# A change to a kernel

A Trainium2 kernel in raw Bass. Each change is traced through the code before it is run; then its result is given, and at the end why.

## The inputs

From the reference program:

~~~python
kernel_name = 'mk_adaln_ffn_d4_seqx_r8_b45e89'
~~~

The reference program's inputs, by name, type and shape:

~~~text
x: float32 [4, 256, 256]
fside_BxSxS_0: float32 [4, 256, 256]
cond_512: float32 [4, 64]
L0_cond_w: float32 [256]
L0_cond_u: float32 [256]
L0_ffn_gate_w: float32 [32, 256]
L0_ffn_gate_bias: float32 [32]
L0_ffn_fc1_w: float32 [128, 256]
L0_ffn_fc2_w: float32 [256, 128]
L0_ffn_w1: float32 [32, 128, 128]
L0_ffn_w2: float32 [32, 128, 128]
L0_ffn_shared_up_w: float32 [512, 256]
L0_ffn_shared_down_w: float32 [256, 512]
L1_cond_w: float32 [256]
L1_cond_u: float32 [256]
L1_ffn_W1: float32 [1024, 256]
L1_ffn_B1: float32 [1024]
L1_ffn_W2: float32 [256, 1024]
L1_ffn_B2: float32 [256]
L2_cond_w: float32 [256]
L2_cond_u: float32 [256]
L2_ffn_gate_weight: float32 [8, 256]
L2_ffn_gate_up_proj: float32 [8, 1024, 256]
L2_ffn_down_proj: float32 [8, 256, 512]
L3_cond_w: float32 [256]
L3_cond_u: float32 [256]
L3_ffn_w1: float32 [1024, 256]
L3_ffn_w2: float32 [1024, 256]
L3_ffn_w3: float32 [256, 1024]
~~~

## The kernel

This version passes the check below. Parts that the changes do not touch are left out, as marked.

~~~python
from contextlib import ExitStack
import concourse.bass as bass
from concourse import mybir
F32 = mybir.dt.float32
F32R = mybir.dt.float32r
BF16 = mybir.dt.bfloat16
ALU = mybir.AluOpType
ACT = mybir.ActivationFunctionType
AX = mybir.AxisListType
P = 128
B, S, C = 4, 256, 256
TOK = B * S
NT = TOK // P
KC = C // P
NBLK = B * KC
HALF = TOK // 2
TH = NT // 2
LAT = INTER = 128
E0, G0 = 32, 4
EG = E0 // G0
SH = 512
HID = 1024
E2, I2 = 8, 512
ROUND = 12582912.0
Q = 127.0
ROUTED_SCALE = 2.5
def wait(eng, sem, value):
    if not isinstance(value, int) or value > 0:
        eng.wait_ge(sem, value)
def build(nc, x_d, kt_d, te_d, w_d, u_d, sm_d, gbias_d, down_d, fc2_d, w1_d, w2_d,
          q1_d, q1b_d, q2_d, q2b_d, rt_d, gu_d, dn_d, t1_d, t2_d, t3_d, out_d):
    with ExitStack() as ctx:
        sems = {}
        def sem(name):
            if name not in sems:
                sems[name] = ctx.enter_context(nc.semaphore(name))
            return sems[name]
# ... lines 38 to 50 left out
        GT = sb("GT", [P, 2, NBLK, S])
# ... lines 52 to 71 left out
        st = sb("st", [P, 12, NT])
# ... lines 73 to 115 left out
        xp = sb("xp", [P, 2, HID])
        gl = sb("gl", [P, 2, HID])
# ... lines 118 to 130 left out
        bank = [ctx.enter_context(nc.psum_tensor(f"bank{i}", [P, 512], F32)) for i in range(8)]
        def one(ap, spec, **kw):
            return ap.rearrange(spec, **kw)
        DONE = [NBLK, 3 * NBLK, 3 * NBLK, 4 * NBLK]
        block = ctx.enter_context(nc.Block())
        @block.sync
        def _(sp):
            for b in range(B):
                sp.dma_start(kT[:, 2 * b:2 * b + 2, :], kt_d[:, 2 * b:2 * b + 2, :]).then_inc(sem(f"kT_in{b}"), 16)
                if b == 0:
                    for dst, src in ((te, te_d), (wl, w_d), (ul, u_d)):
                        sp.dma_start(dst[:], src).then_inc(sem("small_in"), 16)
            for s in range(2):
                sp.dma_start(x[:, TH * s:TH * s + TH, :], x_d[:, TH * s:TH * s + TH, :]).then_inc(sem(f"x_in{s}"), 16)
            sp.dma_start(sm_raw[:], sm_d).then_inc(sem("sm_in"), 16)
            sp.dma_start(gbias[:], gbias_d).then_inc(sem("gbias_in"), 16)
            sp.dma_start(downw[:], down_d).then_inc(sem("down_in"), 16)
            sp.dma_start(fc2w[:], fc2_d).then_inc(sem("fc2_in"), 16)
            for dst, src in ((q1raw, q1_d), (q2raw, q2_d)):
                sp.dma_start(dst[:], src).then_inc(sem("q_in"), 16)
            for dst, src in ((b1bc, q1b_d), (b2bc, q2b_d)):
                sp.dma_start(dst[:], src).then_inc(sem("qb_in"), 16)
            def expert_weights(i, o):
                eg = 2 * i + o
                wait(sp, sem("w1_split"), eg - 1)
                sp.dma_start(w1raw[:, o, :], w1_d[:, eg, :]).then_inc(sem(f"w1_in{o}"), 16)
                wait(sp, sem("y_done"), 8 * eg - 8)
                sp.dma_start(w2raw[:, o, :, :], w2_d[:, eg, :, :]).then_inc(sem(f"w2_in{o}"), 16)
            expert_weights(0, 0)
            expert_weights(0, 1)
            with sp.Fori(1, EG // 2) as i:
                expert_weights(i, 0)
                expert_weights(i, 1)
            sp.wait_ge(sem("x1_ready"), 4)
            sp.dma_start(rtraw[:], rt_d).then_inc(sem("rt_in"), 16)
            def glu_weights(e):
                wait(sp, sem("gu_split"), e)
                sp.dma_start(guraw[:], gu_d[bass.ds(e, 1), :, :, :].rearrange("o p k n -> p (o k) n")
                             ).then_inc(sem("gu_in"), 16)
                wait(sp, sem("dn_split"), e)
                sp.dma_start(dnraw[:], dn_d[bass.ds(e, 1), :, :, :].rearrange("o p k n -> p (o k) n")
                             ).then_inc(sem("dn_in"), 16)
            glu_weights(0)
            sp.wait_ge(sem("x2_ready"), NT)
            for m, src in enumerate((t1_d, t2_d, t3_d)):
                wait(sp, sem("t_quant"), m)
                sp.dma_start(traw[:], src).then_inc(sem("t_in"), 16)
            with sp.Fori(1, E2) as e:
                glu_weights(e)
            for t in range(NT):
                sp.wait_ge(sem("x4_ready"), t + 1)
                sp.dma_start(out_d[:, t, :], x[:, t, :]).then_inc(sem("out_done"), 16)
            sp.wait_ge(sem("out_done"), 16 * NT)
        @block.gpsimd
        def _(pool):
            def wait_alone(name, value):
                wait(pool, sem(name), value)
                if not isinstance(value, int):
                    pool.sem_inc(sem("pool_waited"), 1)
            pool.memset(ident[:], 0.0).then_inc(sem("consts"), 1)
# ... lines 191 to 197 left out
            for low, n in ((low4, G0), (low8, E2)):
                pool.affine_select(out=low[:], in_=low[:], compare_op=ALU.is_gt, fill=0.0, base=0,
                                   pattern=[[1, n], [-1, n]], channel_multiplier=0).then_inc(sem("low_ready"), 1)
            def wkv_sums(n, blk, p):
                wait_alone("eu_ready", n + 1)
                pool.tensor_tensor(eu[:, p, 0, :], eu[:, p, 1, :], kT[:, blk, :], ALU.mult).then_inc(sem("euv_ready"), 1)
                wait_alone("scan_ready", n + 1)
                pool.tensor_tensor(fw[:, p, :, :], fw[:, p, :, :], bw[:, p, :, :], ALU.add).then_inc(sem("both_ready"), 1)
                wait_alone("euv_ready", n + 1)
                wait_alone("both_ready", n + 1)
                pool.tensor_tensor(fw[:, p, :, :], fw[:, p, :, :], eu[:, p, :, :], ALU.add).then_inc(sem("sums_ready"), 1)
# ... lines 209 to 220 left out
            def expert_steps(i, last):
                for o in range(4):
                    q = 4 * i + o
                    wkv_sums(NBLK + q, 2 * i + o // 2, o % 2)
                    if o % 2 and not last:
                        split_w1(i + 1, o // 2)
# ... lines 227 to 239 left out
            for t in range(NT):
                pool.wait_ge(sem("sig_ready"), 2 + t // TH + 1)
                pool.tensor_tensor(x[:, t, :], x[:, t, :], b2bc[:], ALU.add).then_inc(sem("xb_ready"), 1)
            def split_glu(e):
                wait_alone("gu_in", 16 * (e + 1))
                wait_alone("gu_done", 8 * e)
                for k in range(KC):
                    pool.tensor_scalar(guhi[:, k, :], guraw[:, k, :], 1.0, 0.0, ALU.mult, ALU.add).then_inc(sem("gu_high"), 1)
                for k in range(KC):
                    wait_alone("gu_high", 2 * e + k + 1)
                    ins = pool.tensor_tensor(gulo[:, k, :], guraw[:, k, :], guhi[:, k, :].bitcast(F32), ALU.subtract)
                ins.then_inc(sem("gu_split"), 1)
                wait_alone("dn_in", 16 * (e + 1))
                wait_alone("d_done", 8 * e)
                pool.tensor_scalar(dnhi[:], dnraw[:], 1.0, 0.0, ALU.mult, ALU.add).then_inc(sem("dn_high"), 1)
                wait_alone("dn_high", e + 1)
                pool.tensor_tensor(dnlo[:], dnraw[:], dnhi[:].bitcast(F32), ALU.subtract).then_inc(sem("dn_split"), 1)
            split_glu(0)
            for m in range(3):
                pool.wait_ge(sem("tsum_part"), m + 1)
                pool.partition_all_reduce(ws[:, 12 + m:13 + m], ws[:, 9 + m:10 + m], P,
                                          bass.bass_isa.ReduceOp.add).then_inc(sem("tsum_ready"), 1)
                pool.wait_ge(sem("tscale_ready"), m + 1)
                pool.tensor_scalar(traw[:], traw[:], ws[:, 18 + m:19 + m], ROUND, ALU.mult, ALU.add).then_inc(sem("t_step"), 1)
                pool.wait_ge(sem("t_step"), 2 * m + 1)
                pool.tensor_scalar(traw[:], traw[:], ROUND + 1.0, ROUND - 1.0, ALU.min, ALU.max).then_inc(sem("t_step"), 1)
                pool.wait_ge(sem("t_step"), 2 * m + 2)
                pool.tensor_scalar(tw[:, m, :], traw[:], -ROUND, 1.0, ALU.add, ALU.mult).then_inc(sem("t_quant"), 1)
            wkv_sums(3 * NBLK, 0, 0)
            def glu_step(e, p):
                split_glu(e)
                wkv_sums(3 * NBLK + e, e, p)
            glu_step(1, 1)
            with pool.Fori(1, E2 // 2) as i:
                glu_step(2 * i, 0)
                glu_step(2 * i + 1, 1)
            def rms_stats(mean_sq, root, absmax, out, sum_name, max_name, n, out_name):
                pool.wait_ge(sem(sum_name), n)
                pool.tensor_scalar(mean_sq, mean_sq, 1.0, 1e-6, ALU.mult, ALU.add).then_inc(sem("p3"), 1)
                p3[0] += 1
                pool.wait_ge(sem("p3"), p3[0])
                pool.tensor_tensor(root, mean_sq, half, ALU.pow).then_inc(sem("p3"), 1)
                p3[0] += 1
                pool.wait_ge(sem("p3"), p3[0])
                pool.wait_ge(sem(max_name), n)
                pool.tensor_tensor(out, absmax, root, ALU.mult).then_inc(sem(out_name), 1)
            p3 = [0]
            pool.memset(st[:, 11, :], -0.5).then_inc(sem("p3"), 1)
            p3[0] += 1
            pool.wait_ge(sem("p3"), p3[0])
# ... lines 290 to 297 left out
        def _(act):
            act.wait_ge(sem("small_in"), 48)
            act.activation(wl[:], wl[:], ACT.Exp).then_inc(sem("a0"), 1)
            act.wait_ge(sem("a0"), 1)
            act.activation(wl[:], wl[:], ACT.Exp, scale=-1.0).then_inc(sem("wl_ready"), 1)
            act.wait_ge(sem("te_sum"), 1)
            act.activation(tfb[:, 1, :], tfb[:, 0, :], ACT.Exp, scale=-1.0).then_inc(sem("te_exp"), 1)
            def wkv_exp(n, p):
                wait(act, sem("kup_ready"), n + 1)
                act.activation(eu[:, p, 1, :], eu[:, p, 1, :], ACT.Exp).then_inc(sem("eu_ready"), 1)
# ... lines 308 to 312 left out
            def sigmoid_x(l):
                for s in range(2):
                    if l == 0:
                        act.wait_ge(sem(f"x_in{s}"), 16)
                    elif l == 1:
                        act.wait_ge(sem("x1_ready"), 2 * s + 2)
                    elif l == 2:
                        act.wait_ge(sem("x2_ready"), TH * s + TH)
                    else:
                        act.wait_ge(sem("acc_ready"), 8 * (E2 - 1) + TH * s + TH)
                    act.activation(cond[:, TH * s:TH * s + TH, :], x[:, TH * s:TH * s + TH, :],
                                   ACT.Sigmoid).then_inc(sem("sig_ready"), 1)
            def cond_high(n0):
                for s in range(2):
                    for k in range(KC):
                        n = n0 + 2 * s + k
                        act.wait_ge(sem("cT_ready"), n + 1)
                        act.activation(cThi[:, k, HALF * s:HALF * s + HALF], bank[2 + n % 2][:], ACT.Copy
                                       ).then_inc(sem("cT_high"), 1)
# ... lines 332 to 344 left out
            def relu_scaled(q, o, j):
                eg = q // 2 if isinstance(q, int) else None
                t = TH * (o % 2) + j
                wait(act, sem("h0_ready"), 4 * q + j - 1)
                wait(act, sem("z_ready"), 4 * q + j + 1)
                act.wait_ge(sem("cw0_ready"), 1)
                for e in range(4):
                    ins = act.activation(rl[:, j % 2, e * P:e * P + P], bank[j][:, e * P:e * P + P], ACT.Relu,
                                         scale=cw0[:, t, bass.ds(4 * relu_scaled.eg + e, 1)])
                ins.then_inc(sem("r_ready"), 1)
            def hT_copy(q, e):
                wait(act, sem("y_done"), 4 * q + e - 1)
                wait(act, sem("t_ready"), 4 * q + e + 1)
                act.activation(hT[:, e % 2, :], bank[6 + e % 2][:], ACT.Copy).then_inc(sem("hT_ready"), 1)
            relu_scaled.eg = 0
            for j in range(4):
                relu_scaled(0, 0, j)
            def expert_steps(i, last):
                for o in range(4):
                    q = 4 * i + o
                    more = not (last and o == 3)
                    relu_scaled.eg = 2 * i + (o + 1) // 2
                    wkv_exp(NBLK + q, o % 2)
                    if more:
                        relu_scaled(q + 1, (o + 1) % 4, 0)
                        relu_scaled(q + 1, (o + 1) % 4, 1)
                    hT_copy(q, 0)
                    if more:
                        relu_scaled(q + 1, (o + 1) % 4, 2)
                    hT_copy(q, 1)
                    if more:
                        relu_scaled(q + 1, (o + 1) % 4, 3)
                    hT_copy(q, 2)
                    hT_copy(q, 3)
            expert_steps(0, False)
            with act.Fori(1, EG // 2 - 1) as i:
                expert_steps(i, False)
            expert_steps(EG // 2 - 1, True)
# ... lines 383 to 385 left out
            sigmoid_x(1)
            def l1_first(t):
                p = t % 2
                act.wait_ge(sem("q1t_ready"), t + 1)
                wait(act, sem("m1_ready"), t - 1)
                act.activation(qT[:, p, :, :], bank[4][:, 0:C], ACT.Copy, bias=-ROUND).then_inc(sem("q1T_ready"), 1)
            def l1_gelu(t):
                p = t % 2
                wait(act, sem("q2t_ready"), 2 * t - 2)
                act.wait_ge(sem("pre_ready"), t + 1)
                act.activation(gl[:, p, :], xp[:, p, :], ACT.Gelu_apprx_tanh).then_inc(sem("gelu_ready"), 1)
            def l1_second(t, tag=""):
                p = t % 2
                wait(act, sem("m2_ready" + tag), t - 1)
                for h in range(2):
                    act.wait_ge(sem("q2t_ready" + tag), 2 * t + h + 1)
                    act.activation(q2T[:, p, 4 * h:4 * h + 4, :], bank[5 + h][:], ACT.Copy, bias=-ROUND
                                   ).then_inc(sem("q2T_ready" + tag), 1)
            for t in range(-1, NT):
                if t + 1 < NT:
                    l1_first(t + 1)
                if t >= 0:
                    l1_second(t)
                if t + 1 < NT:
                    l1_gelu(t + 1)
            sigmoid_x(2)
            cond_high(4)
            act.wait_ge(sem("lsub_ready"), 1)
            act.activation(r2[:, 1, :, :], r2[:, 1, :, :], ACT.Exp).then_inc(sem("lexp_ready"), 1)
            def silu_gate(u, p):
                wait(act, sem("hh_ready"), u - 1)
                wait(act, sem("gu_done"), u + 1)
                act.activation(sl[:, p, :], bank[2 * p][:], ACT.Silu).then_inc(sem("sl_ready"), 1)
            def glu_step(e, p):
                wkv_exp(3 * NBLK + e, p)
                for j in range(8):
                    silu_gate(8 * e + j, j % 2)
            glu_step(0, 0)
            glu_step(1, 1)
            with act.Fori(1, E2 // 2) as i:
                glu_step(2 * i, 0)
                glu_step(2 * i + 1, 1)
            sigmoid_x(3)
            for t in range(NT):
                act.wait_ge(sem("cond_ready"), 12 + t // 2 + 1)
                ins = act.activation(xp[:, t // TH, C * (t % TH):C * (t % TH) + C], cond[:, t, :], ACT.Square, scale=C ** -0.5, accum_out=st[:, 4, t:t + 1])
            ins.then_inc(sem("c3_sq"), 1)
            def l3_first(t):
                p = t % 2
                act.wait_ge(sem("q1t3_ready"), t + 1)
                wait(act, sem("m13_ready"), t - 1)
                act.activation(qT[:, p, :, :], bank[4][:, 0:C], ACT.Copy, bias=-ROUND).then_inc(sem("q1T3_ready"), 1)
            def l3_silu(t):
                p = t % 2
                act.wait_ge(sem("m13_ready"), t + 1)
                wait(act, sem("h3_ready"), t - 1)
                for h in range(2):
                    ins = act.activation(xp[:, p, 512 * h:512 * h + 512], bank[h][:], ACT.Silu, scale=st[:, 9, t:t + 1])
                ins.then_inc(sem("silu3_ready"), 1)
            def l3_square(t):
                p = t % 2
                act.wait_ge(sem("h3_ready"), t + 1)
                wait(act, sem("h3_sq"), t)
                wait(act, sem("q23_ready"), t - 1)
                act.activation(junk[:], gl[:, p, :], ACT.Square, scale=HID ** -0.5, accum_out=pt[:, 4, p:p + 1]
                               ).then_inc(sem("h3_sq"), 1)
            for t in range(-1, NT):
                if t + 1 < NT:
                    l3_first(t + 1)
                if t >= 0:
                    l1_second(t, "3")
                if t + 1 < NT:
                    l3_silu(t + 1)
                    l3_square(t + 1)
        @block.vector
        def _(dve):
            count = [0]
            def chain(ins):
                count[0] += 1
                ins.then_inc(sem("dve_step"), 1)
                dve.wait_ge(sem("dve_step"), count[0])
            dve.wait_ge(sem("small_in"), 48)
            dve.tensor_reduce(tfb[:, 0, :], te[:], AX.X, ALU.add).then_inc(sem("te_sum"), 1)
            def side_exp(b):
                dve.wait_ge(sem(f"kT_in{b}"), 16)
                dve.tensor_scalar(ekk[:, 2 * b:2 * b + 2, 1, :], kT[:, 2 * b:2 * b + 2, :], 30.0, None, ALU.min
                                  ).then_inc(sem("kmin_ready"), 1)
            side_exp(0)
# ... lines 474 to 487 left out
            def col(ap, i):
                return ap[:, i:i + 1] if isinstance(i, int) else ap[:, bass.ds(i, 1)]
            def wkv_kup(n, l, blk, p):
                wait(dve, sem("sums_ready"), n - 1)
                dve.tensor_scalar(eu[:, p, 1, :], kT[:, blk, :], col(ubf, NBLK * l + blk), 30.0, ALU.add, ALU.min
                                  ).then_inc(sem("kup_ready"), 1)
                dve.tensor_copy(ekb[:, p, :, :], ekk[:, blk, :, :]).then_inc(sem("ekb_ready"), 1)
            def wkv_scan(n, l, blk, p, part):
                d = part % 2
                if part == 0:
                    wait(dve, sem("G_ready"), n - 1)
                if part < 2:
                    dve.tensor_tensor_scan(fw[:, p, d, :], col(decf, NBLK * l + blk).to_broadcast([P, S]),
                                           ekk[:, blk, d, :], 0.0, ALU.mult, ALU.add)
                else:
                    wait(dve, sem("ekb_ready"), n + 1)
                    ins = dve.tensor_tensor_scan(bw[:, p, d, S - 2::-1], ekb[:, p, d, S - 1:0:-1],
                                                 col(decf, NBLK * l + blk).to_broadcast([P, S - 1]), 0.0, ALU.add, ALU.mult)
                    if part == 3:
                        ins.then_inc(sem("scan_ready"), 1)
            def wkv_gain(n, l, blk, p):
                wait(dve, sem("sums_ready"), n + 1)
                dve.tensor_scalar(fw[:, p, 1, :], fw[:, p, 1, :], 1e-8, None, ALU.max).then_inc(sem("den_ready"), 1)
                wait(dve, sem("den_ready"), n + 1)
                dve.reciprocal(fw[:, p, 1, :], fw[:, p, 1, :]).then_inc(sem("rden_ready"), 1)
                wait(dve, sem("rden_ready"), n + 1)
                dve.scalar_tensor_tensor(out=GT[:, l % 2, blk, :], in0=fw[:, p, 0, :], scalar=col(gf, blk),
                                         in1=fw[:, p, 1, :], op0=ALU.mult, op1=ALU.mult).then_inc(sem("G_ready"), 1)
# ... lines 516 to 529 left out
            def make_cond(l):
                for b in range(B):
                    m = 4 * l + b
                    dve.wait_ge(sem("G_turned"), m + 1)
                    dve.wait_ge(sem("sig_ready"), 2 * l + b // 2 + 1)
                    dve.tensor_tensor(cond[:, 2 * b:2 * b + 2, :], bank[b % 2][:].rearrange("p (t c) -> p t c", t=2),
                                      cond[:, 2 * b:2 * b + 2, :], ALU.mult).then_inc(sem("cond_ready"), 1)
# ... lines 537 to 568 left out
            def r(i, n=NT * E0):
                return rt[:, i, 0:n]
            def g8(i, w=8):
                return rt[:, i, 0:NT * G0 * w].rearrange("p (t w) -> p t w", w=w)
# ... lines 573 to 595 left out
            def over8(i):
                return rt[:, i, 0:NT * G0].rearrange("p (t o) -> p t o", o=1).to_broadcast([P, NT * G0, 8])
# ... lines 598 to 624 left out
            def expert_h(q, o, j):
                wait(dve, sem("r_ready"), 4 * q + j + 1)
                dve.scalar_tensor_tensor(out=hx[:, o % 2, j, :], in0=bank[j][:], scalar=0.0, in1=rl[:, j % 2, :],
                                         op0=ALU.max, op1=ALU.mult).then_inc(sem("h0_ready"), 1)
# ... lines 629 to 631 left out
            def expert_steps(i, last):
                for o in range(4):
                    q = 4 * i + o
                    n, l, blk, p = NBLK + q, 1 + o % 2, 2 * i + o // 2, o % 2
                    wkv_kup(n, l, blk, p)
                    for j in range(4):
                        if j < 2:
                            wkv_scan(n, l, blk, p, 2 * j)
                            wkv_scan(n, l, blk, p, 2 * j + 1)
                        if not (last and o == 3):
                            expert_h(q + 1, o + 1, j)
                    wkv_gain(n, l, blk, p)
            expert_steps(0, False)
            with dve.Fori(1, EG // 2 - 1) as i:
                expert_steps(i, False)
            expert_steps(EG // 2 - 1, True)
            dve.wait_ge(sem("wmax_ready"), 1)
            chain(dve.reciprocal(ws[:, 4:6], ws[:, 2:4]))
            dve.tensor_scalar(ws[:, 6:8], ws[:, 4:6], Q, None, ALU.mult).then_inc(sem("wscale_ready"), 1)
            dve.wait_ge(sem("wscale_ready"), 1)
            chain(dve.tensor_scalar(ws[:, 4:6], ws[:, 2:4], 1.0 / (Q * Q), None, ALU.mult))
            for v in range(4):
                dve.wait_ge(sem("fo_ready"), v + 1)
# ... lines 655 to 661 left out
            chain(dve.tensor_scalar(st[:, 3, :], st[:, 0, :], ws[:, 4:5], None, ALU.mult))
            def quant_rows(t, scale, ready, free):
                p = t % 2
                wait(dve, sem(free), t - 1)
                dve.tensor_scalar(qf[:, p, :], cond[:, t, :], scale[:, t:t + 1], ROUND, ALU.mult, ALU.add
                                  ).then_inc(sem(ready), 1)
            def l1_pre(t):
                p = t % 2
                dve.wait_ge(sem("m1_ready"), t + 1)
                wait(dve, sem("gelu_ready"), t - 1)
                for h in range(2):
                    ins = dve.scalar_tensor_tensor(out=xp[:, p, 512 * h:512 * h + 512], in0=bank[2 * p + h][:],
                                                   scalar=st[:, 3, t:t + 1], in1=b1bc[:, 512 * h:512 * h + 512],
                                                   op0=ALU.mult, op1=ALU.add)
                ins.then_inc(sem("pre_ready"), 1)
            def l1_quant(t):
                p = t % 2
                dve.wait_ge(sem("gelu_ready"), t + 1)
                chain(dve.tensor_reduce(pt[:, 0, p:p + 1], gl[:, p, :], AX.X, ALU.max, apply_absolute_value=True))
                chain(dve.reciprocal(pt[:, 1, p:p + 1], pt[:, 0, p:p + 1]))
                dve.tensor_scalar(pt[:, 3, p:p + 1], pt[:, 0, p:p + 1], ws[:, 5:6], None, ALU.mult)
                chain(dve.tensor_scalar(pt[:, 2, p:p + 1], pt[:, 1, p:p + 1], Q, None, ALU.mult))
                dve.tensor_scalar(gl[:, p, :], gl[:, p, :], pt[:, 2, p:p + 1], ROUND, ALU.mult, ALU.add
                                  ).then_inc(sem("q2_ready"), 1)
            def l1_out(t):
                dve.wait_ge(sem("m2_ready"), t + 1)
                dve.wait_ge(sem("xb_ready"), t + 1)
                dve.scalar_tensor_tensor(out=x[:, t, :], in0=bank[7][:, 0:C], scalar=pt[:, 3, t % 2:t % 2 + 1],
                                         in1=x[:, t, :], op0=ALU.mult, op1=ALU.add).then_inc(sem("x2_ready"), 1)
            dve.wait_ge(sem("qb_in"), 32)
            quant_rows(0, st[:, 2, :], "q1_ready", "q1t_ready")
            for t in range(-1, NT + 1):
                if t + 2 < NT:
                    quant_rows(t + 2, st[:, 2, :], "q1_ready", "q1t_ready")
                if t + 1 < NT:
                    l1_pre(t + 1)
                if t >= 1:
                    l1_out(t - 1)
                if 0 <= t < NT:
                    l1_quant(t)
            make_cond(2)
            dve.wait_ge(sem("rt_in"), 16)
            chain(dve.tensor_copy(rthi[:], rtraw[:]))
            dve.tensor_tensor(rtlo[:], rtraw[:], rthi[:].bitcast(F32), ALU.subtract).then_inc(sem("rt_split"), 1)
            cond_low(4)
            lg = bank[4][:, 0:NT * E2].rearrange("p (t e) -> p t e", e=E2)
            def per_token(i):
                return r2[:, i, :, 0:1].to_broadcast([P, NT, E2])
            dve.wait_ge(sem("logit_ready"), 1)
            chain(dve.tensor_reduce(r2[:, 0, :, 0:1], lg, AX.X, ALU.max))
# ... lines 712 to 715 left out
            chain(dve.tensor_tensor(r2[:, 4, :, :], r2[:, 1, :, :], per_token(3), ALU.mult))
            sq = [r2c[:, i, :, :].rearrange("p t (g h) -> p t g h", g=E2) for i in range(2)]
            ranks(r2[:, 4, :, :], low8, E2, sq[0], sq[1], r2[:, 5, :, :])
            chain(dve.tensor_scalar(r2[:, 5, :, :], r2[:, 5, :, :], 2.0, None, ALU.is_lt))
            chain(dve.tensor_tensor(r2[:, 6, :, :], r2[:, 5, :, :], r2[:, 4, :, :], ALU.mult))
            chain(dve.tensor_reduce(r2[:, 7, :, 0:1], r2[:, 6, :, :], AX.X, ALU.add))
            chain(dve.reciprocal(r2[:, 8, :, 0:1], r2[:, 7, :, 0:1]))
            chain(dve.tensor_tensor(cw2[:], r2[:, 6, :, :], per_token(8), ALU.mult))
            for m in range(3):
                dve.wait_ge(sem("t_in"), 16 * m + 16)
                dve.tensor_reduce(ws[:, 9 + m:10 + m], traw[:], AX.X, ALU.add, apply_absolute_value=True).then_inc(sem("tsum_part"), 1)
                dve.wait_ge(sem("tsum_ready"), m + 1)
                chain(dve.tensor_scalar(ws[:, 15 + m:16 + m], ws[:, 12 + m:13 + m], 1.0 / (C * HID), 1e-5, ALU.mult, ALU.max))
                dve.reciprocal(ws[:, 18 + m:19 + m], ws[:, 15 + m:16 + m]).then_inc(sem("tscale_ready"), 1)
            def glu_h(e, s, j):
# ... lines 731 to 739 left out
            cw2f = cw2[:].rearrange("p t e -> p (t e)")
            def glu_step(e, p):
                n = 3 * NBLK + e
                wkv_kup(n, 3, e, p)
                for s in range(2):
                    for j in range(4):
                        glu_h(e, s, j)
                        if j % 2:
                            wkv_scan(n, 3, e, p, 2 * s + j // 2)
                wkv_gain(n, 3, e, p)
                for t in range(NT):
                    v = 8 * e + t
                    wait(dve, sem("d_done"), v + 1)
                    dve.scalar_tensor_tensor(out=x[:, t, :], in0=bank[4 + t % 4][:, 0:C], scalar=col(cw2f, E2 * t + e),
                                             in1=x[:, t, :], op0=ALU.mult, op1=ALU.add).then_inc(sem("acc_ready"), 1)
            glu_step(0, 0)
            glu_step(1, 1)
            with dve.Fori(1, E2 // 2) as i:
                glu_step(2 * i, 0)
                glu_step(2 * i + 1, 1)
            make_cond(3)
            dve.wait_ge(sem("cond_ready"), 16)
            dve.tensor_reduce(st[:, 6, :], cond[:], AX.X, ALU.max, apply_absolute_value=True).then_inc(sem("c3_max"), 1)
            dve.tensor_scalar(ws[:, 21:24], ws[:, 15:18], 1.0 / Q, None, ALU.mult)
            dve.wait_ge(sem("c3_stat"), 1)
            chain(dve.tensor_scalar(st[:, 7, :], st[:, 7, :], 1e-5, None, ALU.max))
            chain(dve.reciprocal(st[:, 8, :], st[:, 7, :]))
            chain(dve.tensor_tensor(st[:, 8, :], st[:, 8, :], st[:, 5, :], ALU.mult))
            dve.tensor_scalar(st[:, 8, :], st[:, 8, :], Q, None, ALU.mult)
            dve.tensor_scalar(st[:, 9, :], st[:, 7, :], ws[:, 21:22], None, ALU.mult)
            chain(dve.tensor_scalar(st[:, 10, :], st[:, 7, :], ws[:, 22:23], None, ALU.mult))
            def l3_h(t):
                p = t % 2
                dve.wait_ge(sem("silu3_ready"), t + 1)
                wait(dve, sem("q2t_ready3"), 2 * t - 2)
                for h in range(2):
                    ins = dve.scalar_tensor_tensor(out=gl[:, p, 512 * h:512 * h + 512], in0=bank[2 + h][:],
                                                   scalar=st[:, 10, t:t + 1], in1=xp[:, p, 512 * h:512 * h + 512],
                                                   op0=ALU.mult, op1=ALU.mult)
                ins.then_inc(sem("h3_ready"), 1)
            def l3_max(t):
                p = t % 2
                dve.wait_ge(sem("h3_ready"), t + 1)
                dve.tensor_reduce(pt[:, 6, p:p + 1], gl[:, p, :], AX.X, ALU.max, apply_absolute_value=True
                                  ).then_inc(sem("h3_max"), 1)
            def l3_quant(t):
                p = t % 2
                dve.wait_ge(sem("h3_stat"), t + 1)
                chain(dve.tensor_scalar(pt[:, 0, p:p + 1], pt[:, 7, p:p + 1], 1e-5, None, ALU.max))
                chain(dve.reciprocal(pt[:, 1, p:p + 1], pt[:, 0, p:p + 1]))
                dve.tensor_scalar(pt[:, 3, p:p + 1], pt[:, 0, p:p + 1], ws[:, 23:24], None, ALU.mult)
                chain(dve.tensor_scalar(pt[:, 2, p:p + 1], pt[:, 1, p:p + 1], pt[:, 5, p:p + 1], Q, ALU.mult, ALU.mult))
                dve.tensor_scalar(gl[:, p, :], gl[:, p, :], pt[:, 2, p:p + 1], ROUND, ALU.mult, ALU.add
                                  ).then_inc(sem("q23_ready"), 1)
            def l3_out(t):
                dve.wait_ge(sem("m2_ready3"), t + 1)
                dve.scalar_tensor_tensor(out=x[:, t, :], in0=bank[7][:, 0:C], scalar=pt[:, 3, t % 2:t % 2 + 1],
                                         in1=x[:, t, :], op0=ALU.mult, op1=ALU.add).then_inc(sem("x4_ready"), 1)
            quant_rows(0, st[:, 8, :], "q13_ready", "q1t3_ready")
            for t in range(-1, NT + 1):
                if t + 2 < NT:
                    quant_rows(t + 2, st[:, 8, :], "q13_ready", "q1t3_ready")
                if t >= 1:
                    l3_out(t - 1)
                if 0 <= t < NT:
                    l3_quant(t)
                if t + 1 < NT:
                    l3_h(t + 1)
                    l3_max(t + 1)
        @block.tensor
        def _(pe):
            def mm3(out, lhs, rhs, start, stop):
                pe.matmul(out, lhs[0], rhs[0], start=start, stop=False)
                pe.matmul(out, lhs[0], rhs[1], start=False, stop=False)
                return pe.matmul(out, lhs[1], rhs[0], start=False, stop=stop)
            def turn_gain(l):
                for b in range(B):
                    m = 4 * l + b
                    pe.wait_ge(sem("G_ready"), 2 * b + 2 if l == 0 else DONE[l])
                    wait(pe, sem("cond_ready"), m - 1)
                    for u in range(2):
                        for k in range(KC):
                            ins = pe.transpose(bank[b % 2][:, u * C + k * P:u * C + k * P + P],
                                               GT[:, l % 2, 2 * b + k, u * P:u * P + P], ident[:])
                    ins.then_inc(sem("G_turned"), 1)
# ... lines 825 to 833 left out
            def cT(k, a, b):
                return cThi[:, k, a:b], cTlo[:, k, a:b]
# ... lines 836 to 904 left out
            def expert_steps(i, last):
                for o in range(4):
                    q = 4 * i + o
                    z = (lambda j: None) if last and o == 3 else (lambda j: expert_z(q + 1, i, o + 1, j))
                    z(0)
                    z(1)
                    expert_turn(q, o, 0)
                    z(2)
                    expert_turn(q, o, 1)
                    expert_y(q, i, o, 0)
                    z(3)
                    expert_turn(q, o, 2)
                    expert_y(q, i, o, 1)
                    expert_turn(q, o, 3)
                    expert_y(q, i, o, 2)
                    expert_y(q, i, o, 3)
# ... lines 921 to 934 left out
                                        start=True, stop=True)
                    ins.then_inc(sem("fo_ready"), 1)
            turn_gain_1 = turn_gain
            pe.wait_ge(sem("x1_ready"), 2)
            turn_gain_1(1)
            pe.wait_ge(sem("q_quant"), 2)
            def first(t, tag, quant, free, quants, weights, banks):
                p = t % 2
                pe.wait_ge(sem(quant), t + 1)
                wait(pe, sem("q1T" + tag + "_ready"), t)
                for k in range(KC):
                    ins = pe.transpose(bank[4][:, k * P:k * P + P], qf[:, p, k * P:k * P + P], ident[:])
                ins.then_inc(sem("q1t" + tag + "_ready"), 1)
                pe.wait_ge(sem("q1T" + tag + "_ready"), t + 1)
                wait(pe, sem(free[0]), t + free[1])
                for b, w in zip(banks(p), weights):
                    for k in range(KC):
                        ins = pe.matmul(bank[b][:], qT[:, p, k, :], w(k), start=(k == 0), stop=(k == KC - 1))
                ins.then_inc(sem("m1" + tag + "_ready"), 1)
            def second(t, tag, quant, out_ready, weight):
                p = t % 2
                pe.wait_ge(sem(quant), t + 1)
                for h in range(2):
                    wait(pe, sem("q2T_ready" + tag), 2 * t - 1 + h)
                    for j in range(4):
                        c = 4 * h + j
                        ins = pe.transpose(bank[5 + h][:, j * P:j * P + P], gl[:, p, c * P:c * P + P], ident[:])
                    ins.then_inc(sem("q2t_ready" + tag), 1)
                wait(pe, sem(out_ready), t)
                for c in range(8):
                    if c % 4 == 0:
                        pe.wait_ge(sem("q2T_ready" + tag), 2 * t + c // 4 + 1)
                    ins = pe.matmul(bank[7][:, 0:C], q2T[:, p, c, :], weight(c), start=(c == 0), stop=(c == 7))
                ins.then_inc(sem("m2_ready" + tag), 1)
            w_first = [lambda k, h=h: q1w[:, k, 512 * h:512 * h + 512] for h in range(2)]
            pe.wait_ge(sem("cond_ready"), 8)
            for t in range(-1, NT):
                if t + 1 < NT:
                    first(t + 1, "", "q1_ready", ("pre_ready", -1), None, w_first, lambda p: (2 * p, 2 * p + 1))
                if t >= 0:
                    second(t, "", "q2_ready", "x2_ready", lambda c: q2w[:, c, :])
            turn_gain(2)
            turn_cond(2, 4)
            pe.wait_ge(sem("rt_split"), 1)
            pe.wait_ge(sem("cT_low"), 8)
            for t in range(NT):
                for k in range(KC):
                    ins = mm3(bank[4][:, t * E2:t * E2 + E2], cT(k, t * P, t * P + P), (rthi[:, k, :], rtlo[:, k, :]),
                              k == 0, k == KC - 1)
            ins.then_inc(sem("logit_ready"), 1)
            def glu_step(e):
                pe.wait_ge(sem("gu_split"), e + 1)
                for s in range(2):
                    for j in range(4):
                        u, p = 8 * e + 4 * s + j, j % 2
                        wait(pe, sem("hh_ready"), u - 1)
                        for up in range(2):
                            for k in range(KC):
                                w = slice(up * I2 + j * P, up * I2 + j * P + P)
                                ins = mm3(bank[2 * p + up][:], (guhi[:, k, w], gulo[:, k, w]),
                                          cT(k, HALF * s, HALF * s + HALF), k == 0, k == KC - 1)
                        ins.then_inc(sem("gu_done"), 1)
                pe.wait_ge(sem("dn_split"), e + 1)
                for s in range(2):
                    wait(pe, sem("hlo_ready"), 8 * e + 4 * s + 4)
                    for t in range(TH):
                        v = 8 * e + 4 * s + t
                        wait(pe, sem("acc_ready"), v - 3)
                        for j in range(4):
                            ins = mm3(bank[4 + t][:, 0:C], (hhi[:, s, j, t * P:t * P + P], hlo[:, s, j, t * P:t * P + P]),
                                      (dnhi[:, j, :], dnlo[:, j, :]), j == 0, j == 3)
                        ins.then_inc(sem("d_done"), 1)
            pe.wait_ge(sem("lexp_ready"), 1)
            glu_step(0)
            with pe.Fori(1, E2) as e:
                glu_step(e)
            turn_gain(3)
            pe.wait_ge(sem("t_quant"), 3)
            pe.wait_ge(sem("cond_ready"), 16)
            w_first = [lambda k, m=m, h=h: tw[:, m, HID * k + 512 * h:HID * k + 512 * h + 512]
                       for m in range(2) for h in range(2)]
            for t in range(-1, NT):
                if t + 1 < NT:
                    first(t + 1, "3", "q13_ready", ("h3_ready", 0), None, w_first, lambda p: (0, 1, 2, 3))
                if t >= 0:
                    second(t, "3", "q23_ready", "x4_ready", lambda c: tw[:, 2, C * c:C * c + C])
def kernel(x, fside_BxSxS_0, cond_512, L0_cond_w, L0_cond_u, L0_ffn_gate_w, L0_ffn_gate_bias, L0_ffn_fc1_w,
           L0_ffn_fc2_w, L0_ffn_w1, L0_ffn_w2, L0_ffn_shared_up_w, L0_ffn_shared_down_w, L1_cond_w, L1_cond_u,
           L1_ffn_W1, L1_ffn_B1, L1_ffn_W2, L1_ffn_B2, L2_cond_w, L2_cond_u, L2_ffn_gate_weight,
           L2_ffn_gate_up_proj, L2_ffn_down_proj, L3_cond_w, L3_cond_u, L3_ffn_w1, L3_ffn_w2, L3_ffn_w3):
    import numpy as np
    import concourse.bacc as bacc
    from concourse.bass_utils import run_bass_kernel_spmd
    def rows(w, inner):
        w = np.asarray(w).T
        return w.reshape(inner // P, P, w.shape[1]).transpose(1, 0, 2)
    def spread(v):
        v = np.asarray(v).reshape(1, -1)
        return np.broadcast_to(v, (P, v.shape[1]))
    def channels(*vs):
        return np.stack([np.asarray(v).reshape(KC, P).T for v in vs], axis=1)
# ... lines 1036 to 1039 left out
    ins = {
        "x": xs.reshape(NT, P, C).transpose(1, 0, 2),
        "kt": np.asarray(fside_BxSxS_0).reshape(B, S, KC, P).transpose(3, 0, 2, 1).reshape(P, NBLK, S),
        "te": spread(cond_512).reshape(P, B, 64),
        "w": channels(L0_cond_w, L1_cond_w, L2_cond_w, L3_cond_w),
        "u": channels(L0_cond_u, L1_cond_u, L2_cond_u, L3_cond_u),
# ... lines 1046 to 1060 left out
    for name, a in ins.items():
        a = np.ascontiguousarray(a)
        arrays["in_" + name] = a
        args.append(nc.dram_tensor("in_" + name, a.shape, mybir.dt.from_np(a.dtype), kind="ExternalInput").ap())
    out = nc.dram_tensor("out_x", (P, NT, C), F32, kind="ExternalOutput").ap()
# ... lines 1066 to 1069 left out
~~~

## The check

Each version is built for the chip and then run in the instruction-level simulator with its race detector on. The run must end, and the outputs must be finite and agree with the reference within bounds. A version can fail by a data race, a semaphore race, a deadlock, NaN or inf, wrong values, a read of memory that it has not written, or a refusal by the build. The simulator fills memory that was never written with NaN and refuses most reads of bytes that still belong to an earlier tile. The race detector takes semaphore waits and drains, with what follows from them, as order. Queue order serves between TensorE's matmuls and transposes, except in the row-tile case below; on another engine it does not order a compute instruction's write after an earlier compute instruction's read, whatever the distance. It also counts as data races, when nothing orders them, two engines on one PSUM bank and 32-partition quadrant, reads included; two matmuls from different row tiles of one tiling mode into one bank and quadrant; and two Pool instructions in which different Q7 cores both read or both write the same 16 partitions, the cores being counted from each operand's start partition. A wait on an engine's compute instruction covers its earlier compute instructions. Most reads of SBUF or PSUM bytes last written under another tensor's name are refused, padding included.

## Change 1, to the kernel above

~~~diff
--- before.py
+++ after.py
@@ -175,7 +175,9 @@
             for m, src in enumerate((t1_d, t2_d, t3_d)):
                 wait(sp, sem("t_quant"), m)
                 sp.dma_start(traw[:], src).then_inc(sem("t_in"), 16)
-            with sp.Fori(1, E2) as e:
+                if m < 2:
+                    glu_weights(m + 1)
+            with sp.Fori(3, E2) as e:
                 glu_weights(e)
             for t in range(NT):
                 sp.wait_ge(sem("x4_ready"), t + 1)
@@ -255,7 +257,7 @@
                 wait_alone("dn_high", e + 1)
                 pool.tensor_tensor(dnlo[:], dnraw[:], dnhi[:].bitcast(F32), ALU.subtract).then_inc(sem("dn_split"), 1)
             split_glu(0)
-            for m in range(3):
+            def ternary(m):
                 pool.wait_ge(sem("tsum_part"), m + 1)
                 pool.partition_all_reduce(ws[:, 12 + m:13 + m], ws[:, 9 + m:10 + m], P,
                                           bass.bass_isa.ReduceOp.add).then_inc(sem("tsum_ready"), 1)
@@ -265,12 +267,15 @@
                 pool.tensor_scalar(traw[:], traw[:], ROUND + 1.0, ROUND - 1.0, ALU.min, ALU.max).then_inc(sem("t_step"), 1)
                 pool.wait_ge(sem("t_step"), 2 * m + 2)
                 pool.tensor_scalar(tw[:, m, :], traw[:], -ROUND, 1.0, ALU.add, ALU.mult).then_inc(sem("t_quant"), 1)
-            wkv_sums(3 * NBLK, 0, 0)
             def glu_step(e, p):
                 split_glu(e)
+                if isinstance(e, int) and e <= 3:
+                    ternary(e - 1)
                 wkv_sums(3 * NBLK + e, e, p)
-            glu_step(1, 1)
-            with pool.Fori(1, E2 // 2) as i:
+            wkv_sums(3 * NBLK, 0, 0)
+            for e in range(1, 4):
+                glu_step(e, e % 2)
+            with pool.Fori(2, E2 // 2) as i:
                 glu_step(2 * i, 0)
                 glu_step(2 * i + 1, 1)
             def rms_stats(mean_sq, root, absmax, out, sum_name, max_name, n, out_name):
@@ -364,11 +369,11 @@
                     q = 4 * i + o
                     more = not (last and o == 3)
                     relu_scaled.eg = 2 * i + (o + 1) // 2
-                    wkv_exp(NBLK + q, o % 2)
                     if more:
                         relu_scaled(q + 1, (o + 1) % 4, 0)
                         relu_scaled(q + 1, (o + 1) % 4, 1)
                     hT_copy(q, 0)
+                    wkv_exp(NBLK + q, o % 2)
                     if more:
                         relu_scaled(q + 1, (o + 1) % 4, 2)
                     hT_copy(q, 1)
@@ -401,13 +406,13 @@
                     act.wait_ge(sem("q2t_ready" + tag), 2 * t + h + 1)
                     act.activation(q2T[:, p, 4 * h:4 * h + 4, :], bank[5 + h][:], ACT.Copy, bias=-ROUND
                                    ).then_inc(sem("q2T_ready" + tag), 1)
-            for t in range(-1, NT):
-                if t + 1 < NT:
-                    l1_first(t + 1)
+            for t in range(-2, NT):
+                if t + 2 < NT:
+                    l1_first(t + 2)
+                if 0 <= t + 1 < NT:
+                    l1_gelu(t + 1)
                 if t >= 0:
                     l1_second(t)
-                if t + 1 < NT:
-                    l1_gelu(t + 1)
             sigmoid_x(2)
             cond_high(4)
             act.wait_ge(sem("lsub_ready"), 1)
@@ -433,30 +438,31 @@
             def l3_first(t):
                 p = t % 2
                 act.wait_ge(sem("q1t3_ready"), t + 1)
-                wait(act, sem("m13_ready"), t - 1)
+                wait(act, sem("m13_ready"), 2 * t - 2)
                 act.activation(qT[:, p, :, :], bank[4][:, 0:C], ACT.Copy, bias=-ROUND).then_inc(sem("q1T3_ready"), 1)
             def l3_silu(t):
                 p = t % 2
-                act.wait_ge(sem("m13_ready"), t + 1)
-                wait(act, sem("h3_ready"), t - 1)
                 for h in range(2):
-                    ins = act.activation(xp[:, p, 512 * h:512 * h + 512], bank[h][:], ACT.Silu, scale=st[:, 9, t:t + 1])
-                ins.then_inc(sem("silu3_ready"), 1)
+                    act.wait_ge(sem("m13_ready"), 2 * t + h + 1)
+                    wait(act, sem("h3_ready"), 2 * t + h - 3)
+                    act.activation(xp[:, p, 512 * h:512 * h + 512], bank[h][:], ACT.Silu, scale=st[:, 9, t:t + 1]
+                                   ).then_inc(sem("silu3_ready"), 1)
             def l3_square(t):
                 p = t % 2
-                act.wait_ge(sem("h3_ready"), t + 1)
+                act.wait_ge(sem("h3_ready"), 2 * t + 2)
                 wait(act, sem("h3_sq"), t)
                 wait(act, sem("q23_ready"), t - 1)
                 act.activation(junk[:], gl[:, p, :], ACT.Square, scale=HID ** -0.5, accum_out=pt[:, 4, p:p + 1]
                                ).then_inc(sem("h3_sq"), 1)
-            for t in range(-1, NT):
-                if t + 1 < NT:
-                    l3_first(t + 1)
+            for t in range(-2, NT):
+                if 0 <= t + 1 < NT:
+                    l3_silu(t + 1)
+                if t + 2 < NT:
+                    l3_first(t + 2)
+                if 0 <= t + 1 < NT:
+                    l3_square(t + 1)
                 if t >= 0:
                     l1_second(t, "3")
-                if t + 1 < NT:
-                    l3_silu(t + 1)
-                    l3_square(t + 1)
         @block.vector
         def _(dve):
             count = [0]
@@ -635,12 +641,12 @@
                     n, l, blk, p = NBLK + q, 1 + o % 2, 2 * i + o // 2, o % 2
                     wkv_kup(n, l, blk, p)
                     for j in range(4):
-                        if j < 2:
-                            wkv_scan(n, l, blk, p, 2 * j)
-                            wkv_scan(n, l, blk, p, 2 * j + 1)
                         if not (last and o == 3):
                             expert_h(q + 1, o + 1, j)
-                    wkv_gain(n, l, blk, p)
+                        wkv_scan(n, l, blk, p, j)
+                        if j == 2 and o:
+                            wkv_gain(n - 1, 1 + (o - 1) % 2, 2 * i + (o - 1) // 2, 1 - p)
+                wkv_gain(n, l, blk, p)
             expert_steps(0, False)
             with dve.Fori(1, EG // 2 - 1) as i:
                 expert_steps(i, False)
@@ -689,16 +695,15 @@
                 dve.scalar_tensor_tensor(out=x[:, t, :], in0=bank[7][:, 0:C], scalar=pt[:, 3, t % 2:t % 2 + 1],
                                          in1=x[:, t, :], op0=ALU.mult, op1=ALU.add).then_inc(sem("x2_ready"), 1)
             dve.wait_ge(sem("qb_in"), 32)
-            quant_rows(0, st[:, 2, :], "q1_ready", "q1t_ready")
-            for t in range(-1, NT + 1):
-                if t + 2 < NT:
-                    quant_rows(t + 2, st[:, 2, :], "q1_ready", "q1t_ready")
-                if t + 1 < NT:
+            for t in range(-3, NT + 1):
+                if t + 3 < NT:
+                    quant_rows(t + 3, st[:, 2, :], "q1_ready", "q1t_ready")
+                if 0 <= t + 1 < NT:
                     l1_pre(t + 1)
+                if 0 <= t < NT:
+                    l1_quant(t)
                 if t >= 1:
                     l1_out(t - 1)
-                if 0 <= t < NT:
-                    l1_quant(t)
             make_cond(2)
             dve.wait_ge(sem("rt_in"), 16)
             chain(dve.tensor_copy(rthi[:], rtraw[:]))
@@ -721,7 +726,7 @@
             chain(dve.tensor_reduce(r2[:, 7, :, 0:1], r2[:, 6, :, :], AX.X, ALU.add))
             chain(dve.reciprocal(r2[:, 8, :, 0:1], r2[:, 7, :, 0:1]))
             chain(dve.tensor_tensor(cw2[:], r2[:, 6, :, :], per_token(8), ALU.mult))
-            for m in range(3):
+            def ternary_scale(m):
                 dve.wait_ge(sem("t_in"), 16 * m + 16)
                 dve.tensor_reduce(ws[:, 9 + m:10 + m], traw[:], AX.X, ALU.add, apply_absolute_value=True).then_inc(sem("tsum_part"), 1)
                 dve.wait_ge(sem("tsum_ready"), m + 1)
@@ -752,9 +757,11 @@
                     wait(dve, sem("d_done"), v + 1)
                     dve.scalar_tensor_tensor(out=x[:, t, :], in0=bank[4 + t % 4][:, 0:C], scalar=col(cw2f, E2 * t + e),
                                              in1=x[:, t, :], op0=ALU.mult, op1=ALU.add).then_inc(sem("acc_ready"), 1)
-            glu_step(0, 0)
-            glu_step(1, 1)
-            with dve.Fori(1, E2 // 2) as i:
+            for e in range(4):
+                glu_step(e, e % 2)
+                if e < 3:
+                    ternary_scale(e)
+            with dve.Fori(2, E2 // 2) as i:
                 glu_step(2 * i, 0)
                 glu_step(2 * i + 1, 1)
             make_cond(3)
@@ -770,16 +777,15 @@
             chain(dve.tensor_scalar(st[:, 10, :], st[:, 7, :], ws[:, 22:23], None, ALU.mult))
             def l3_h(t):
                 p = t % 2
-                dve.wait_ge(sem("silu3_ready"), t + 1)
                 wait(dve, sem("q2t_ready3"), 2 * t - 2)
                 for h in range(2):
-                    ins = dve.scalar_tensor_tensor(out=gl[:, p, 512 * h:512 * h + 512], in0=bank[2 + h][:],
+                    dve.wait_ge(sem("silu3_ready"), 2 * t + h + 1)
+                    dve.scalar_tensor_tensor(out=gl[:, p, 512 * h:512 * h + 512], in0=bank[2 + h][:],
                                                    scalar=st[:, 10, t:t + 1], in1=xp[:, p, 512 * h:512 * h + 512],
-                                                   op0=ALU.mult, op1=ALU.mult)
-                ins.then_inc(sem("h3_ready"), 1)
+                                                   op0=ALU.mult, op1=ALU.mult).then_inc(sem("h3_ready"), 1)
             def l3_max(t):
                 p = t % 2
-                dve.wait_ge(sem("h3_ready"), t + 1)
+                dve.wait_ge(sem("h3_ready"), 2 * t + 2)
                 dve.tensor_reduce(pt[:, 6, p:p + 1], gl[:, p, :], AX.X, ALU.max, apply_absolute_value=True
                                   ).then_inc(sem("h3_max"), 1)
             def l3_quant(t):
@@ -795,17 +801,16 @@
                 dve.wait_ge(sem("m2_ready3"), t + 1)
                 dve.scalar_tensor_tensor(out=x[:, t, :], in0=bank[7][:, 0:C], scalar=pt[:, 3, t % 2:t % 2 + 1],
                                          in1=x[:, t, :], op0=ALU.mult, op1=ALU.add).then_inc(sem("x4_ready"), 1)
-            quant_rows(0, st[:, 8, :], "q13_ready", "q1t3_ready")
-            for t in range(-1, NT + 1):
-                if t + 2 < NT:
-                    quant_rows(t + 2, st[:, 8, :], "q13_ready", "q1t3_ready")
+            for t in range(-3, NT + 1):
+                if t + 3 < NT:
+                    quant_rows(t + 3, st[:, 8, :], "q13_ready", "q1t3_ready")
+                if 0 <= t + 1 < NT:
+                    l3_h(t + 1)
+                    l3_max(t + 1)
+                if 0 <= t < NT:
+                    l3_quant(t)
                 if t >= 1:
                     l3_out(t - 1)
-                if 0 <= t < NT:
-                    l3_quant(t)
-                if t + 1 < NT:
-                    l3_h(t + 1)
-                    l3_max(t + 1)
         @block.tensor
         def _(pe):
             def mm3(out, lhs, rhs, start, stop):
@@ -938,7 +943,7 @@
             pe.wait_ge(sem("x1_ready"), 2)
             turn_gain_1(1)
             pe.wait_ge(sem("q_quant"), 2)
-            def first(t, tag, quant, free, quants, weights, banks):
+            def first(t, tag, quant, weights, banks):
                 p = t % 2
                 pe.wait_ge(sem(quant), t + 1)
                 wait(pe, sem("q1T" + tag + "_ready"), t)
@@ -946,11 +951,15 @@
                     ins = pe.transpose(bank[4][:, k * P:k * P + P], qf[:, p, k * P:k * P + P], ident[:])
                 ins.then_inc(sem("q1t" + tag + "_ready"), 1)
                 pe.wait_ge(sem("q1T" + tag + "_ready"), t + 1)
-                wait(pe, sem(free[0]), t + free[1])
-                for b, w in zip(banks(p), weights):
+                if not tag:
+                    wait(pe, sem("pre_ready"), t - 1)
+                for n, (b, w) in enumerate(zip(banks(p), weights)):
+                    if tag and n % 2 == 0:
+                        wait(pe, sem("h3_ready"), 2 * t + n // 2 - 1)
                     for k in range(KC):
                         ins = pe.matmul(bank[b][:], qT[:, p, k, :], w(k), start=(k == 0), stop=(k == KC - 1))
-                ins.then_inc(sem("m1" + tag + "_ready"), 1)
+                    if n % 2:
+                        ins.then_inc(sem("m1" + tag + "_ready"), 1)
             def second(t, tag, quant, out_ready, weight):
                 p = t % 2
                 pe.wait_ge(sem(quant), t + 1)
@@ -968,9 +977,9 @@
                 ins.then_inc(sem("m2_ready" + tag), 1)
             w_first = [lambda k, h=h: q1w[:, k, 512 * h:512 * h + 512] for h in range(2)]
             pe.wait_ge(sem("cond_ready"), 8)
-            for t in range(-1, NT):
-                if t + 1 < NT:
-                    first(t + 1, "", "q1_ready", ("pre_ready", -1), None, w_first, lambda p: (2 * p, 2 * p + 1))
+            for t in range(-2, NT):
+                if t + 2 < NT:
+                    first(t + 2, "", "q1_ready", w_first, lambda p: (2 * p, 2 * p + 1))
                 if t >= 0:
                     second(t, "", "q2_ready", "x2_ready", lambda c: q2w[:, c, :])
             turn_gain(2)
@@ -1012,10 +1021,10 @@
             pe.wait_ge(sem("t_quant"), 3)
             pe.wait_ge(sem("cond_ready"), 16)
             w_first = [lambda k, m=m, h=h: tw[:, m, HID * k + 512 * h:HID * k + 512 * h + 512]
-                       for m in range(2) for h in range(2)]
-            for t in range(-1, NT):
-                if t + 1 < NT:
-                    first(t + 1, "3", "q13_ready", ("h3_ready", 0), None, w_first, lambda p: (0, 1, 2, 3))
+                       for h in range(2) for m in range(2)]
+            for t in range(-2, NT):
+                if t + 2 < NT:
+                    first(t + 2, "3", "q13_ready", w_first, lambda p: (0, 2, 1, 3))
                 if t >= 0:
                     second(t, "3", "q23_ready", "x4_ready", lambda c: tw[:, 2, C * c:C * c + C])
 def kernel(x, fside_BxSxS_0, cond_512, L0_cond_w, L0_cond_u, L0_ffn_gate_w, L0_ffn_gate_bias, L0_ffn_fc1_w,
~~~

### Trace

1. The diff in order.
- SP: `glu_weights(m + 1)` goes between the `traw` loads (m = 0, 1); the loop becomes `Fori(3, E2)`.
- Pool: the ternary code becomes `ternary(m)`, called in `glu_step` for e = 1..3 between `split_glu` and `wkv_sums`; e = 1..3 unrolled, `Fori(2, 4)` after.
- ACT experts: `wkv_exp` moves behind `hT_copy(q, 0)`.
- ACT layer 1: `l1_first` one tile earlier, `l1_gelu` before `l1_second`.
- ACT layer 3: `m13_ready`, `h3_ready`, `silu3_ready` count two per tile; new loop order.
- DVE experts: one scan per j; `wkv_gain(n - 1)` at j = 2, the last gain after the o loop.
- DVE layer 1: `quant_rows` one ahead, `l1_quant` before `l1_out`.
- DVE layer 2: `ternary_scale(e)` after `glu_step(e)`, e = 0..2.
- DVE layer 3: halves counted separately, new order.
- PE: `first` loses arguments and runs two ahead; layer-3 banks (0, 2, 1, 3).

2. SP, Pool and DVE in layer 2: is there a cycle? SP loads `t_in` 16, then `glu_weights(1)` waits `gu_split` 1 and `dn_split` 1, which `split_glu(0)` gives. Pool runs `wkv_sums(24)`, then `split_glu(1)`: `gu_in` 32, `gu_done` 8, `dn_in` 32, `d_done` 8. These need PE step 0 and DVE `glu_step(0)`, whose `wkv_gain(24)` waits `sums_ready` 25, already issued by Pool. DVE then does `ternary_scale(0)`: reduce, `tsum_part` 1, wait `tsum_ready` 1. Pool reaches `ternary(0)` after `split_glu(1)`, without needing DVE step 1, and waits `tscale_ready` 1, which DVE supplies. `t_quant` 1 releases SP for m = 1, then `glu_weights(2)` (`gu_split` 2 is past).

3. Second trip: `split_glu(2)` waits `gu_in` 48 and `gu_done` 16. DVE `glu_step(1)` needs `sums_ready` 26, from Pool's `wkv_sums(25)` before `split_glu(2)`. Third: `split_glu(3)` needs `gu_in` 64 from the first Fori trip on SP, reached after `t_quant` 2 and `gu_split` 3. `ternary(2)` meets `tsum_part` 3 after DVE `glu_step(2)`. PE's `t_quant` 3 comes before layer 3. No cycle. Parities e % 2 equal the former (1,1), (2i,0), (2i+1,1).

4. Is `traw` overwritten early? Load m waits `t_quant` m, the last Pool read; DVE's reduce precedes `tscale_ready`, which precedes Pool's first write. `chain` in `ternary_scale` runs in unrolled code, so its counts stay exact. `wait_alone` now omits some `pool_waited` increments; no printed line waits on that semaphore. The allocations of `traw` and `tw` are left out.

5. Expert phase, step q, n = 8 + q. Can `wkv_kup(n)` before `wkv_gain(n - 1)` spoil a buffer? `eu[p]`, `ekb[p]` and `bw[p]` belong to n - 2; `sums_ready` n - 1 covers Pool's reads and, through `scan_ready`, the earlier scans. `fw[p]` is rewritten by part 0 after `G_ready` n - 1, that is gain n - 2, issued at j = 2 of the previous step (or at the end of `expert_steps` for o = 0's predecessor). The deferred gain uses `1 - p`, l = 1 + (o-1)%2 and blk 2i + (o-1)//2, exactly step o-1's values. After the loop, n, l, blk, p hold o = 3. `scan_ready` sits on part 3; a wait on it covers parts 0 to 2, and the gain in between touches the other p.

6. Deadlock there? `wkv_gain(n - 1)` in step q waits `sums_ready` n: Pool needs `scan_ready` n (step q-1) and `eu_ready` n. ACT issues that exp in step q-1 after `relu_scaled(q, 0)`, `relu_scaled(q, 1)` and `hT_copy(q-1, 0)`. The relus' `h0_ready` waits reach 4q, from DVE step q-2. The copy needs `t_ready` 4q-3, a PE transpose of hx for q-1, also written in step q-2. DVE's `expert_h(q+1, 2)`, ahead of the gain, needs ACT's relu after `wkv_exp(n)`, which needs only `kup_ready` n+1 from the step's start. `expert_z`, `expert_turn`, `expert_y` and `split_w1` are left out; the printed order adds no backward edge.

7. Layer 1 start. PE: first(0), first(1), first(2), second(0). DVE: quant 0; quant 1; quant 2 (`q1t_ready` 1), pre 0; quant 3 (`q1t_ready` 2), pre 1, quant of gl 0; then quant 4 (3), pre 2, l1_quant(1), l1_out(0). first(2) waits `pre_ready` 1 for banks 0 and 1, and `q1T_ready` 3 from ACT's third `l1_first`, which waits `m1_ready` 1. ACT's `l1_gelu(1)` needs `pre_ready` 2, from DVE t = 0. `l1_gelu(2)` needs `q2t_ready` 2: second(0)'s transposes need only `q2_ready` 1.

8. Middle trip t. PE first(t+2) follows second(t-1), whose product waits `x2_ready` t-1, i.e. `l1_out(t-2)` at the end of DVE trip t-1. That trip needs `gelu_ready` t (ACT trip t-2), `m1_ready` t+1 (PE trip t-2) and `m2_ready` t-1: all earlier. Last: DVE t = NT does only `l1_out(NT-1)`. The trips drain.

9. `pt[:, 3, p]`: is the write in `l1_quant(t)` ordered after the read in `l1_out(t-2)`, now that `l1_out(t-1)`'s `m2_ready` wait comes later? `l1_out(t-2)` is issued in trip t-1. `l1_quant(t)` first issues a chained `tensor_reduce` and waits on its `dve_step`, which covers earlier DVE instructions; the `pt[:, 3]` write follows two such waits. `pt[:, 0]`'s unchained reader of t-2 is followed by the chained `pt[:, 2]` write. Both are ordered; layer 3 has the same chains.

10. Layer-3 counts. `w_first` is h0m0, h0m1, h1m0, h1m1 on banks 0, 2, 1, 3: each weight keeps its bank. For tile t half h, `m13_ready` and `h3_ready` are 2t+h+1. PE waits `h3_ready` 2t-1 before banks 0/2 and 2t before 1/3: both halves of t-1, and DVE's wait on `silu3_ready` covers ACT's read of bank 0 or 1. `l3_first` waits 2t-2, all of first(t-2). `l3_silu` waits 2t+h-3, half h of t-2 in `xp`. `l3_square` and `l3_max` wait 2t+2. While ACT and DVE read banks 0 and 2, PE writes 1 and 3, so banks are disjoint.

11. Layer-3 progress. PE first(1) needs `h3_ready` 1, 2 from DVE `l3_h(0)` at t = -1, fed by ACT `l3_silu(0)`, now before `l3_first(1)`. At t = 0: silu(1) needs `m13_ready` 3, 4 from first(1); first(2) needs `h3_ready` 3, 4 from `l3_h(1)`; `l3_quant(0)` needs `h3_stat` 1 after square(0) at ACT t = -1. At trip t, `l3_h(t+1)` needs `q2t_ready3` 2t, second(t-1) of PE trip t-1. Its product needs `x4_ready` t-1, from DVE trip t-1. No cycle.

12. `pt[:, 6, p]`: `l3_max(t)` rewrites what Pool read for t-2; `l3_quant(t-2)`, one trip earlier, waited `h3_stat` t-1. `pt[:, 5, p]` is rewritten by Pool only after square(t), which waits `q23_ready` t-1. `gl[p]` in `l3_h(t)` follows `q2t_ready3` 2t-2, and that same `l3_quant(t-2)` follows the square. The Pool calls are left out; the `rms_stats` signature shows only `root` and `absmax`, and that these are `pt[:, 5]` and `pt[:, 6]` is likely.

13. No new operand kind or engine appears; integer e in `bass.ds(e, 1)` and `col` matches the earlier e = 0 use. The riskiest access is the `pt[:, 3]` write after its deferred read, closed by the `chain` on the reduce. The next is `fw[p]`, closed by the `G_ready` n - 1 wait. No fault was found in the printed lines, so the forecast is a pass, with some doubt for the lines left out.

Verdict before the run: it passes the check (chance of passing: 86 in 100).

### Result

The version passed the check.

## Why change 1 passed

A near version deadlocked:

~~~text
DeadlockException: Deadlock detected!
simulate(): machine quiescent with 14 timeline(s) still parked — deadlock:
  Core 0: PL waits for SP, SP waits for PL.
  The program has branches, so an instruction said to be still to come may never run.
  Core 0: PL is stuck at I-531 (EventSemaphore, just before kernel.py:247): gu_in (Sem122) is 16 and must be >= 32. SP I-204 (DMACopy, kernel.py:168) would add 16, but comes 6 instructions after I-191, where SP is stuck.
  Core 0: SP is stuck at I-191 (DMACopy, kernel.py:177): t_quant (Sem126) is 0 and must be >= 1. PL I-55
~~~

From that version to this one:

~~~diff
--- before.py
+++ after.py
@@ -176,5 +176,7 @@
                 wait(sp, sem("t_quant"), m)
                 sp.dma_start(traw[:], src).then_inc(sem("t_in"), 16)
-            with sp.Fori(1, E2) as e:
+                if m < 2:
+                    glu_weights(m + 1)
+            with sp.Fori(3, E2) as e:
                 glu_weights(e)
             for t in range(NT):
@@ -266,16 +268,12 @@
                 pool.wait_ge(sem("t_step"), 2 * m + 2)
                 pool.tensor_scalar(tw[:, m, :], traw[:], -ROUND, 1.0, ALU.add, ALU.mult).then_inc(sem("t_quant"), 1)
-            wkv_sums(3 * NBLK, 0, 0)
             def glu_step(e, p):
                 split_glu(e)
+                if isinstance(e, int) and e <= 3:
+                    ternary(e - 1)
                 wkv_sums(3 * NBLK + e, e, p)
-            split_glu(1)
-            ternary(0)
-            ternary(1)
-            wkv_sums(3 * NBLK + 1, 1, 1)
-            split_glu(2)
-            ternary(2)
-            wkv_sums(3 * NBLK + 2, 2, 0)
-            glu_step(3, 1)
+            wkv_sums(3 * NBLK, 0, 0)
+            for e in range(1, 4):
+                glu_step(e, e % 2)
             with pool.Fori(2, E2 // 2) as i:
                 glu_step(2 * i, 0)
@@ -760,10 +758,9 @@
                     dve.scalar_tensor_tensor(out=x[:, t, :], in0=bank[4 + t % 4][:, 0:C], scalar=col(cw2f, E2 * t + e),
                                              in1=x[:, t, :], op0=ALU.mult, op1=ALU.add).then_inc(sem("acc_ready"), 1)
-            glu_step(0, 0)
-            ternary_scale(0)
-            ternary_scale(1)
-            glu_step(1, 1)
-            ternary_scale(2)
-            with dve.Fori(1, E2 // 2) as i:
+            for e in range(4):
+                glu_step(e, e % 2)
+                if e < 3:
+                    ternary_scale(e)
+            with dve.Fori(2, E2 // 2) as i:
                 glu_step(2 * i, 0)
                 glu_step(2 * i + 1, 1)
~~~

The easiest place to break is layer 2, where SP feeds Pool both `traw` and the GLU weights from one in-order program. Pool runs `split_glu(1)` before `ternary(0)`. `split_glu(1)` waits `gu_in` 32, and only `ternary(0)` raises `t_quant` to 1.

In the near version SP issued the first `traw` load and then stood at `wait(sp, sem("t_quant"), m)` with m = 1, with every `glu_weights` call from e = 1 on behind that loop. The message shows this pair: `gu_in` is 16 and must be >= 32, `t_quant` is 0 and must be >= 1, "PL waits for SP, SP waits for PL".

The line that prevents it is `glu_weights(m + 1)` under `if m < 2`. SP now issues load 0, weights 1, load 1, weights 2, load 2, and then `Fori(3, E2)`. Weights 1 need only `gu_split` 1 and `dn_split` 1, which `split_glu(0)` already gave. The rule comes from the code and the message: a wait must not stand ahead of the increment that its releaser needs.

By reading, this SP hunk breaks the cycle alone; the Pool hunk lets each `ternary(e - 1)` follow its own `split_glu(e)`. The SP hunk without the others is not run.

On a chip. No chip run of this version is shown, and a pass in the simulator leaves that open.

The trace in hindsight. The forecast was right. Step 2 decided it: it followed `t_in` 16, `glu_weights(1)`, `gu_in` 32, `ternary(0)` and `t_quant` 1 in that order, and step 3 carried the pattern to `gu_in` 64 and `tsum_part` 3. The recounts in steps 5 to 12 agree with the code, among them 4q and 4q-3 in step 6 and 2t+h-3 in step 10. Step 6 left `expert_z`, `expert_turn`, `expert_y` and `split_w1` open, step 4 the allocations of `traw` and `tw`, and step 12 took the Pool operands from the `rms_stats` signature. The pass settles those doubts for the simulator check.

To carry over. When loads for two consumers share one issuing engine's program and the consumer's order changes, list the issuer's waits beside the consumer's and check that no load the consumer needs first stands behind a wait that only its later work releases.
